# A change to a kernel

A Trainium2 kernel in raw Bass. Each change is traced through the code before it is run; then its result is given, and at the end why.

## The inputs

From the reference program:

~~~python
kernel_name = 'mk_vit_tower_d1_tok_img768_r4_1faef9'
~~~

The reference program's inputs, by name, type and shape:

~~~text
x: float32 [64, 12, 224, 224]
L0_tok_channel_weights: float32 [12, 192]
L0_attn_Wq: float32 [192, 192]
L0_attn_bq: float32 [192]
L0_attn_Wk: float32 [192, 192]
L0_attn_bk: float32 [192]
L0_attn_Wv: float32 [192, 192]
L0_attn_bv: float32 [192]
L0_ffn_w_router: float32 [4, 192]
L0_ffn_gamma1: float32 [192]
L0_ffn_beta1: float32 [192]
L0_ffn_w1: float32 [1344, 192]
L0_ffn_b1: float32 [1344]
L0_ffn_w2: float32 [384, 960]
L0_ffn_b2: float32 [384]
~~~

## The kernel

This version passes the check below. Parts that the changes do not touch are left out, as marked.

~~~python
from contextlib import ExitStack
import numpy as np
import concourse.bass as bass
from concourse import mybir
ALU = mybir.AluOpType
ACT = mybir.ActivationFunctionType
AX = mybir.AxisListType
F32 = mybir.dt.float32
F16 = mybir.dt.float16
C, SIDE, PATCH = 12, 224, 16
GRID = SIDE // PATCH
T = GRID * GRID
HT = T // 2
D = 192
DC = D // 2
E = 4
# ... lines 17 to 21 left out
Z = 2 * C + 1
ZS = Z + 1
U = E * ZS
GRP = 8
QUAD = 4
PAIR = 2
TILES = 3
PLANES = PAIR * C // TILES
PP = PLANES * GRID
XROW = PATCH * SIDE
NX = 3
# ... lines 33 to 40 left out
NRES = 5
# ... lines 42 to 46 left out
for _name, _w in (("ident", 128), ("plane", TILES * PAIR * C), ("mask8", 128), ("one13", 128),
                  ("mask4", 4 * 32 + 4 * 5), ("col8", GRP), ("col4", QUAD), ("rep25", 128), ("rep13", 128),
                  ("rep12", 24), ("mask2", 24), ("emask", 2 * E), ("last", U), ("rowsel", GRID), ("half", 16)):
# ... lines 50 to 52 left out
def constants():
    c = np.zeros((128, NCONST), np.float32)
    def put(name, a):
        a = np.asarray(a, np.float32)
        at, w = CONST[name]
        c[: a.shape[0], at:at + w] = a.reshape(a.shape[0], w)
    p, q = np.arange(128)[:, None], np.arange(128)[None, :]
    put("ident", p == q)
    plane = np.zeros((PP, TILES, PAIR * C))
    for t in range(TILES):
        for r in range(PP):
            plane[r, t, t * PLANES + r // GRID] = 1
    put("plane", plane)
    put("mask8", p // 16 == q // 16)
    put("one13", (p == q) & (p % 16 == 13))
    j = np.arange(148)[None, :]
    put("mask4", np.where(j < 128, p // 32 == j // 32, p // 32 == (j - 128) // 5))
    put("col8", p // 16 == np.arange(GRP)[None, :])
    put("col4", p // 32 == np.arange(QUAD)[None, :])
    put("rep25", (q % 32 == p)[:Z])
    put("rep13", (q % 16 == p)[:13])
    k = np.arange(24)
    put("rep12", (k[None, :] % 12 == np.arange(12)[:, None]))
    put("mask2", k[None, :] // 12 == k[:, None] // 12)
    d = np.arange(DC)[:, None, None] + DC * np.arange(2)[None, :, None]
    put("emask", d < (D >> (E - 1 - np.arange(E)))[None, None, :])
    put("last", (np.arange(U) % ZS == Z)[None, :])
    put("rowsel", p[:PP] % GRID == np.arange(GRID)[None, :])
    put("half", np.full((128, 16), -0.5))
    return c
PIECES = GRID // 2
ROUNDS = -(-CAP // 8)
AHEAD = 3
SETUP_TILES = 3
# ... lines 87 to 101 stand in the diff
    return [start + pace * k for k in range(TILES * PIECES)]
def cost(table, ops):
    return sum(table.get(op[0], 0) for op in ops if op[0] != "fc2" or table is TENSOR or op[3] == FC2 - 1)
def evenly(plan, count, first, end, quiet=(0, 0)):
    room = [0 if quiet[0] <= k < quiet[1] else max(cost(TENSOR, plan[k]) - cost(VECTOR, plan[k]), 0.05)
            for k in range(first, end)]
    upto = np.concatenate([[0], np.cumsum(room)])
    want = (np.arange(count) + 0.5) / count * upto[-1]
    where = np.searchsorted(upto, want, side="right") - 1
    return [first + int(k) for k in where]
def rounds(plan, dg, at):
    credit, r = 0, 0
    while r < ROUNDS:
        credit = min(credit + max(cost(TENSOR, plan[at]) - cost(VECTOR, plan[at]), 0.65), 2)
        if credit > 0:
            plan[at].append(("choose", dg, r))
            credit -= VECTOR["choose"]
            r += 1
        at += 1
    return at
def routing(dg, at, wide=0):
    ops = [(at, ("take", dg)), (at + 1, ("norm1_scale", dg))]
    at += wide / 2
    ops += [(at + 3.5, ("norm1", dg)), (at + 4.5, ("norm1_turn", dg)), (at + 5.5, ("norm1_key", dg)),
            (at + 6.5, ("own_image", dg, 0, 0))]
    at += 7.5
    for i in range(GRP):
        if i + 1 < GRP:
            ops.append((at + 1.2 * i, ("own_image", dg, i + 1, 0)))
        ops.append((at + 1.2 * i, ("first_max", dg, i)))
    at += 1.2 * GRP
    ops += [(at, ("shift1", dg)), (at + 1, ("shift1_turn", dg)), (at + 2, ("shift1_key", dg)),
# ... lines 134 to 136 left out
        slot = at + i + i // QUAD
# ... lines 138 to 151 left out
    ops = [(at, ("turn_u", dg, 0)), (at + 0.5, ("turn_u", dg, 1)), (at + 1, ("project", dg, 0)), (at + 1.7, ("stack", dg, 0))]
# ... lines 153 to 157 left out
def prologue():
    front = []
    pieces = TILES * PIECES
    for m in range(GRP // PAIR):
        for slot, op in pooling(0, m, steadily(pieces * m, 1), True, 1.2 if m == GRP // PAIR - 1 else 7, 2.2):
            if op[0] not in ("pool", "fetch") or (op[0] == "pool" and TILES * m + op[3] >= SETUP_TILES) \
                    or (op[0] == "fetch" and TILES * m + op[3] >= SETUP_TILES):
                front.append((slot, op))
    end = pieces * GRP // PAIR + 3
    first, at = routing(0, end)
    front += first + [(at + 0.5 * r, ("choose", 0, r)) for r in range(ROUNDS)]
    front += [(end + 34.5, ("fuse", 0, 0)), (at - 4.5, ("fuse", 0, 1)), (at + 0.2, ("fuse", 0, 2))]
    front += choosing(0, at + 0.5 * ROUNDS + 1)
    front += pooling(1, 0, steadily(end + 9, 0.95))
    late = pooling(1, 1, steadily(end + 29, 0.65))
    front += [(at + 0.5 * ROUNDS + 1.7 + 0.5 * (op[0] == "tok") if op[0] in ("planes", "tok") else slot, op)
              for slot, op in late]
    plan = [in_order(front + turning(0, at + 0.5 * ROUNDS + 3))] + opening(0, False)
    for slot, op in in_slots(pooling(1, AHEAD - 1, steadily(1, 0.24))):
        if op[0] not in ("planes", "tok"):
            plan[min(slot, len(plan) - 1)].append(op)
    return sum(plan, [])
def opening(dg, tail):
    plan = []
    last = GRP - 1
    for i in range(GRP):
        ops = []
        plan.append(ops)
        if i == 5:
            ops.append(("gate8", dg))
        if i == 0:
            ops += [("project", dg, 1), ("stack", dg, 1)]
        if i == 3:
            ops.append(("project", dg, 2))
        ops.append(("hidden", dg, i))
        if tail:
            if i == 0:
                ops.append(("mix", dg - 1, last, H // QUAD - 1))
            if i == 1:
                ops += [("norm_turn", dg - 1, last, half) for half in range(2)]
            if i == 2:
                ops.append(("norm_back", dg - 1, last))
            if 2 <= i < 2 + FC2 // 2:
                ops += [("fc2", dg - 1, last, k) for k in range(2 * (i - 2), 2 * (i - 2) + 2)]
        if i == 1:
            ops.append(("values", dg, 0))
        if 1 <= i < 7:
            ops += [("peak", dg, 0, h) for h in range(2 * (i - 1), 2 * (i - 1) + 2)]
        if i == 5:
            ops.append(("shift", dg, 0, 0))
    ops.append(("shift", dg, 0, 1))
# ... lines 209 to 214 stand in the diff
TENSOR = {"peak": 0.19, "score": 0.19, "mix": 0.65, "fc2": 0.89, "hidden": 2, "project": 1.33, "values": 0.66,
          "residual": 0.66, "norm_turn": 0.4, "norm_back": 0.34, "shift": 0.2, "turn_u": 0.18, "planes": 1, "tok": 0.15,
          "first_max": 0.66, "first_exp": 0.66, "first_mix": 0.7, "stream": 0.25, "stream_turn": 0.2,
          "stream_norm": 0.5, "norm1_turn": 0.2, "norm1_key": 0.35, "shift1_turn": 0.2, "shift1_key": 0.35}
def body(pool_next, with_next):
    plan = []
    for i in range(GRP):
        fill = [[] for h in range(H)]
        if i:
            fill[2] = [("shift", 0, i, 1)] + fill[2]
            for half in range(2):
                fill[2 + half] = [("norm_turn", 0, i - 1, half)] + fill[2 + half]
            fill[5] = [("norm_back", 0, i - 1)] + fill[5]
            for k in range(FC2):
                fill[FC2_SLOTS[k]] = [("fc2", 0, i - 1, k)] + fill[FC2_SLOTS[k]]
        for h in range(H):
            if (i, h) in RESIDUAL:
                fill[h] = fill[h] + [("residual", 0, RESIDUAL[i, h])]
        if i + 1 < GRP:
            fill[8] = [("shift", 0, i + 1, 0)] + fill[8]
            fill[11] = [("values", 0, i + 1)] + fill[11]
        if i + 2 < GRP:
            fill[3 if i else 0].append(("stack", 0, i + 2))
        if i + 3 < GRP:
            fill[10] = [("project", 0, i + 3)] + fill[10]
        for h in range(H):
            ops = []
            plan.append(ops)
            if i + 1 < GRP:
                ops.append(("peak", 0, i + 1, h))
            ops.append(("score", 0, i, h))
            ops += fill[h]
            if h in (MIX_LAG, QUAD + MIX_LAG):
                ops.append(("mix", 0, i, h // QUAD - 1))
            if i and h == MIX_LAG - 4:
                ops.append(("mix", 0, i - 1, H // QUAD - 1))
    if not with_next:
        plan.append([("mix", 0, GRP - 1, H // QUAD - 1)])
        plan.append([("norm_turn", 0, GRP - 1, half) for half in range(2)])
        plan.append([("norm_back", 0, GRP - 1)])
        plan.append([("fc2", 0, GRP - 1, k) for k in range(FC2)])
        return sum(plan, [])
    plan += opening(1, True)
    front, at = routing(1, TAKE, 2)
    for slot, op in in_slots(front):
        plan[slot].append(op)
    began = int(at)
    at = rounds(plan, 1, began)
# ... lines 263 to 277 stand in the diff
        into = plan[min(slot, len(plan) - 1)]
        peaks_at = [k for k, other in enumerate(into) if other[0] == "peak"]
        into.insert(peaks_at[0] if slot >= H * GRP and peaks_at else len(into), op)
    return sum(plan, [])
def ring_of(op):
    name, key = op[0], op[1:]
    if name == "hidden":
        ks = [("hid", key + (b,)) for b in range(NF // 2)]
        return ks, ks
    if name == "project":
        ks = [("q", key), ("k", key)]
        return ks, ks
    if name == "mix":
        ks = [("O", key)]
        return ks, ks
    if name == "fc2":
        g, i, k = key
        ks = [("B", (g, i))]
        return (ks if k == 0 else []), (ks if k == FC2 - 1 else [])
    if name in ONE_BANK:
        return [(name, key)], [(name, key)]
    return [], []
ONE_BANK = {"planes", "tok", "norm1_turn", "norm1_key", "first_max", "shift1_turn", "shift1_key", "first_exp",
            "first_mix", "stream", "stream_turn", "stream_norm", "gate_rows", "chosen", "turn_u", "residual", "values",
            "shift", "norm_turn", "norm_back"}
def plan_ring(ops):
    place, count, closed_at, open_ = {}, [0] * MISC, [-MISC + s for s in range(MISC)], set()
    for n, op in enumerate(ops):
        opens, closes = ring_of(op)
        for key in opens:
            free = [s for s in range(MISC) if s not in open_]
            slot = min(free, key=lambda s: closed_at[s])
            place[key] = (slot, count[slot])
            count[slot] += 1
            open_.add(slot)
            if key in closes:
                open_.discard(slot)
                closed_at[slot] = 10 * n + 10 + opens.index(key)
        for key in closes:
            if key not in opens:
                open_.discard(place[key][0])
                closed_at[place[key][0]] = 10 * n + 10
    return place, count
LINKS = {"take": 2, "norm1_scale": 2, "norm1": 1, "shift1": 2, "stream": 1, "stream_norm": 2, "gate_logits": 5,
         "gates": 5, "gate_rows": 1, "choose": 2, "weigh": 1, "gate8": 5}
def link_count(op):
    if op[0] == "choose" and op[2] == ROUNDS - 1:
        return 4
    return LINKS.get(op[0], 0)
def bass_vit_tower(nc, x, cw, Wq, bq, Wk, bk, Wv, bv, w_router, gamma, beta, w1, b1, w2, b2, consts, out):
    B = x.shape[0]
    NG = B // GRP
    sections = {"pro": prologue(), "loop": body(True, True), "pen": body(False, True), "last": body(False, False)}
    sections["first"] = []
    rings = {s: plan_ring(ops) for s, ops in sections.items()}
    links = {s: sum(link_count(op) for op in ops) for s, ops in sections.items()}
    ctx = ExitStack()
    with ctx:
        def sb(name, shape, dt=F32):
            return ctx.enter_context(nc.sbuf_tensor(name, shape, dt))
        def sem(name):
            return ctx.enter_context(nc.semaphore(name))
        cst = sb("cst", [128, NCONST])
        def const(name, rows=128):
            at, w = CONST[name]
            return cst[0:rows, at:at + w]
# ... lines 344 to 349 stand in the diff
        wtok = sb("wtok", [HT, 2, GRP, C])
        tmp = sb("tmp", [HT, 2, GRP, 26])
        var = sb("var", [HT, 8, 2 * GRP])
        a_tok = sb("a_tok", [HT, 2, GRP, 32])
        x_tok = sb("x_tok", [HT, 2, GRP, 16])
        aT = sb("aT", [128, T])
        tT = sb("tT", [128, T])
        tm = sb("tm", [128, 2, T])
        nm1 = sb("nm1", [HT, 2, GRP])
        P1 = sb("P1", [HT, QUAD, 2, T])
        uT = sb("uT", [128, T])
        xT = uT
        urec = sb("urec", [HT, 2, QUAD])
        z_tok = sb("z_tok", [HT, 2, GRP, 32])
        zT = sb("zT", [128, GRP // QUAD, T])
        lg = sb("lg", [HT, 2, GRP, 5])
        soft = sb("soft", [HT, 3, 2 * GRP * E])
        red = sb("red", [HT, 3, 2 * GRP])
        prob = sb("prob", [HT, 2, GRP * E])
        rows = sb("rows", [GRP * E, T])
        top8 = sb("top8", [GRP * E, 8])
        sel = sb("sel", [HT, 2, GRP * E])
        cg = sb("cg", [HT, 2 * GRP, E])
        gate8 = sb("gate8", [HT, 2 * GRP, 8])
        zs = sb("zs", [HT, 2 * GRP, ZS])
        UT = sb("UT", [U, GRP, T])
        hid = sb("hid", [128, GRP, NF, T])
        qk16 = sb("qk16", [DC, 2, 4, T], F16)
        qs = sb("qs", [2 * ODD, NSTACK, H // 2, T], F16)
        ks = sb("ks", [2 * ODD, NSTACK, H // 2, T], F16)
        vals = sb("vals", [HT, 2, 2, H, 32])
# ... lines 381 to 418 left out
        w2_sum = both[0:DC, 0:2 * (HID + D)] \
            .rearrange("p (o f) -> p o f", o=2)
        wa_in = Pb[0:DC, :, :, :].rearrange("p a b c -> p (a b c)")[:, 0:3 * 2 * D].rearrange("p (m o d) -> p m o d", m=3, o=2)
        wa_T = UT[0:DC, :, :].rearrange("p i t -> p (i t)")[:, 0:3 * 2 * D].rearrange("p (m o d) -> p m o d", m=3, o=2)
        early = tmp[0:C, :, :, :].rearrange("p a b c -> p (a b c)")
        cw_in = early[:, 0:D]
        cwc = early[:, D:2 * D]
        mean = sb("mean", [Z, 2])
        cwcT = sb("cwcT", [DC, 2, Z])
        QKp = sb("QKp", [DC, 2, 2, 13])
        wr_in = wtok[0:E, :, :, :].rearrange("p a b c -> p (a b c)")
        RT = sb("RT", [DC, 2, E])
        GcT = sb("GcT", [DC, 2, Z])
        gb = sb("gb", [DC, 2, 2])
        GgT = on_tok[0:DC, 1, 0:2 * ZS].rearrange("p (a b) -> p a b", a=2)
        L = UT[0:DC, :, :].rearrange("p i t -> p (i t)")[:, 3 * 2 * D:3 * 2 * D + 2 * U].rearrange("p (c e z) -> p c e z", c=2, e=E)
        b1_in = M[0:1, :]
        b2_in = oT[0:1, :, :].rearrange("p a b -> p (a b)")[:, 0:3 * D].rearrange("p (a b) -> p a b", a=3)
        A_rep = on_tok[0:13, 0, 0:128].rearrange("p (a b) -> p a b", a=8)
        S_rep = soft[0:Z, :, :].rearrange("p a b -> p (a b)")[:, 0:148]
        S12 = on_tok[0:C, 1, 2 * ZS:2 * ZS + 24]
        w_in, w12_in = sem("w_in"), sem("w12_in")
        late_full, late_free = sem("late_full"), sem("late_free")
        cst_in = sem("cst_in")
        zeroed = sem("zeroed")
        zeroed_dve = sem("zeroed_dve")
        turn_full, turn_free = sem("turn_full"), sem("turn_free")
        su_dve, su_pe, su_act, g_zero = sem("su_dve"), sem("su_pe"), sem("su_act"), sem("g_zero")
        bias_in = sem("bias_in")
        misc_full = [sem(f"misc_full{s}") for s in range(MISC)]
        misc_free = [sem(f"misc_free{s}") for s in range(MISC)]
        peak_full, peak_free = sem("peak_full"), sem("peak_free")
# ... lines 451 to 457 stand in the diff
        a_ready, aT_ready, tT_ready = sem("a_ready"), sem("aT_ready"), sem("tT_ready")
        tm_ready = sem("tm_ready")
        max1 = sem("max1")
        x_ready = sem("x_ready")
        P1_ready = sem("P1_ready")
        uT_ready = sem("uT_ready")
        z_ready, zT_ready = sem("z_ready"), sem("zT_ready")
        gates_in, gates_exp = sem("gates_in"), sem("gates_exp")
        prob_ready, sel_rows, sel_ready = sem("prob_ready"), sem("sel_rows"), sem("sel_ready")
        u_ready = sem("u_ready")
        UT_ready = sem("UT_ready")
        hid_ready = sem("hid_ready")
        resid_ready = sem("resid_ready")
        hi_ready, lo_ready = sem("hi_ready"), sem("lo_ready")
        qk_out = sem("qk_out")
        stack_in = [sem(f"stack_in{s}") for s in range(NSTACK)]
        vals_ready = sem("vals_ready")
        peaks_ready = sem("peaks_ready")
        shift_ready = sem("shift_ready")
        shift_in = [sem(f"shift_in{s}") for s in range(2)]
        oT_ready = sem("oT_ready")
        rden_ready, on_ready, onT_ready = sem("rden_ready"), sem("on_ready"), sem("onT_ready")
        gated, fin_ready = sem("gated"), sem("fin_ready")
        out_done = [sem(f"out_done{s}") for s in range(2)]
        link = sem("link")
        waited = sem("waited")
        block = ctx.enter_context(nc.Block())
        class At:
            def __init__(self, section, g):
                self.section, self.g = section, g
                self.place, self.per = rings[section]
                before = {"first": [], "pro": [], "loop": ["pro"], "pen": ["pro"], "last": ["pro", "pen"]}[section]
                self.turns = {"first": 0, "pro": 0, "loop": g, "pen": NG - 2, "last": NG - 2}[section]
                self.base = [sum(rings[s][1][k] for s in before) for k in range(MISC)]
                self.loop_per = rings["loop"][1]
                self.link_base = sum(links[s] for s in before)
                self.links = 0
            def uses(self, key):
                slot, k = self.place[key]
                return slot, self.turns * self.loop_per[slot] + self.base[slot] + k
            def link_at(self, k):
                return self.turns * links["loop"] + self.link_base + self.links + k
        def run(eng, steps):
            def walk(section, g):
                at = At(section, g)
                for op in sections[section]:
                    if op[0] in steps:
                        steps[op[0]](at, g + op[1], *op[1:])
                    at.links += link_count(op)
            walk("pro", 0)
            for g in range(NG - 2):
                walk("loop", g)
            walk("pen", NG - 2)
            walk("last", NG - 1)
# ... lines 512 to 517 stand in the diff
        for m in range(3):
            turns.append(([(wa_in[:, m, o, DC * c:DC * c + DC], DC * (2 * c + o), DC, DC)
                           for c in range(2) for o in range(2)], wa_T[:, m, :, :].rearrange("p c e -> p (c e)")))
        turns.append(([(wr_in[:, DC * c:DC * c + DC], E * c, E, DC) for c in range(2)],
                      RT[:, :, :].rearrange("p c e -> p (c e)")))
        turns.append(([(cwc[:, DC * c:DC * c + DC], C * c, C, DC) for c in range(2)],
                      cwcT[:, :, C:2 * C]))
        turns.append(([(Gc[:, DC * c:DC * c + DC], Z * c, Z, DC) for c in range(2)],
                      GcT[:, :, :].rearrange("p c e -> p (c e)")))
        NT = len(turns)
        late_turns = []
        for c in range(2):
            for f0 in range(0, 11, 4):
                fs = range(f0, min(f0 + 4, 11))
                end = min(128 * (fs[-1] + 1), F1)
                late_turns.append(([(w1_in[0:min(128, F1 - 128 * f), f, DC * c:DC * c + DC], 128 * (f - f0),
                                min(128, F1 - 128 * f), DC) for f in fs], w1T[:, c, 128 * f0:end]))
        for f0 in range(0, NF, 2):
            late_turns.append(([(w2_sum[:, o, 128 * f:128 * f + 128], D * (f - f0) + DC * o, DC, 128)
                           for f in range(f0, f0 + 2) for o in range(2)],
                          w2T[:, f0:f0 + 2, :].rearrange("p f o -> p (f o)")))
        late_turns.append(([(w2_sum[:, o, HID + DC * c:HID + DC * c + DC], D * c + DC * o, DC, DC)
                       for c in range(2) for o in range(2)],
                      w2T[0:DC, NF:NF + 2, :].rearrange("p f o -> p (f o)")))
        @block.sync
        def _(sp):
            for s in [peak_free, score_free, *shift_in, *out_done, qk_out, gated, on_ready, fin_ready]:
                sp.sem_inc(s, ONE)
            sp.dma_start(cst[:, :], consts).then_inc(cst_in, 16)
            for m, w in enumerate((Wq, Wk, Wv)):
                sp.dma_start(wa_in[:, m, :, :], w.rearrange("(o p) d -> p o d", p=DC)).then_inc(w_in, 16)
            sp.dma_start(cw_in[:, :], cw).then_inc(w_in, 16)
# ... lines 550 to 561 left out
            for t in range(NX + 1, NX + SETUP_TILES):
                sp.wait_ge(pooled, t - NX + 1)
                sp.dma_start(xt[:, t % NX, :], x_tile(0, t)).then_inc(x_in[t % NX], 16)
            sp.wait_ge(pooled, TILES * GRP // PAIR - 1)
# ... lines 566 to 605 left out
            run(sp, {"project": project, "stack": stack, "shift": shift, "fc2": fc2})
# ... lines 607 to 609 left out
        def _(pe):
# ... lines 611 to 662 left out
            def fuse(at, G_, dg, part):
# ... lines 664 to 676 left out
                for n4, (f, end) in enumerate(M_PARTS):
# ... lines 678 to 681 left out
                    mm = pe.matmul(o, const("last", 1), b1_in[:, f:end], start=False, stop=True)
                mm.then_inc(su_pe, 1)
            def planes(at, G_, dg, m):
                ps, full = ring(at, "planes", (dg, m))
                pe.wait_ge(masked, 4 * G_ + m + 1)
                for t in range(TILES):
                    mm = pe.matmul(ps[0:PAIR * C, 0:T],
                                   const("plane", PP)[:, PAIR * C * t:PAIR * C * t + PAIR * C],
                                   spread_p[:, t, :, :].rearrange("p a b -> p (a b)"),
                                   start=(t == 0), stop=(t == TILES - 1))
# ... lines 692 to 705 left out
            def norm1_turn(at, G_, dg):
                turn_x(at, ("norm1_turn", (dg,)), a_ready, G_ + 1)
# ... lines 708 to 888 left out
            run(pe, {"fuse": fuse, "planes": planes, "tok": tok, "norm1_turn": norm1_turn, "norm1_key": norm1_key,
# ... lines 890 to 896 left out
        def _(act):
            act.dma_start(xt[:, 0, :], x_tile(0, 0)).then_inc(x_in[0], 16)
            act.wait_ge(w_in, 16 * W_LOADS)
            for t in range(1, NX):
                act.dma_start(xt[:, t, :], x_tile(0, t)).then_inc(x_in[t], 16)
            act.wait_ge(pooled, 1)
            act.dma_start(xt[:, 0, :], x_tile(0, NX)).then_inc(x_in[0], 16)
            for n_, (parts, dst) in enumerate(turns):
                if n_ == NT - 1:
                    act.wait_ge(su_pe, 1)
                    act.copy(QKp[:, :, :, 0:12], banks[0][0:DC, 0:48].rearrange("p (m c k) -> p m c k", m=2, c=2)) \
                        .then_inc(su_act, 1)
                act.wait_ge(turn_full, n_ + 1)
                rows_ = parts[0][3]
                cols = parts[-1][1] + parts[-1][2]
                src = misc_ps[n_ % MISC][0:rows_, 0:cols]
                if len(dst.shape) == 3:
                    src = src.rearrange("p (c e) -> p c e", c=2)
                act.copy(dst, src).then_inc(turn_free, 1)
            def fuse(at, G_, dg, part):
                if part < 2:
                    for n_ in range(LATE_W1 * part, LATE_W1 if part == 0 else len(late_turns)):
                        parts, dst = late_turns[n_]
                        act.wait_ge(late_full, n_ + 1)
                        act.copy(dst, banks[n_ % MISC][0:parts[0][3], 0:parts[-1][1] + parts[-1][2]]).then_inc(late_free, 1)
                    return
                act.wait_ge(su_pe, 10)
                for n4, (f, end) in enumerate(M_PARTS):
                    dst, src = M[:, f:end], banks[n4][0:U, 0:end - f]
                    if f == HID:
                        dst = dst.rearrange("u (m c d h) -> u m c d h", m=2, c=2, d=DH)
                        src = src.rearrange("u (m h c d) -> u m c d h", m=2, c=2, d=DH)
                        act.copy(dst[:, 0], src[:, 0])
                        dst, src = dst[:, 1], src[:, 1]
                    last = act.copy(dst, src)
                last.then_inc(su_act, 1)
            def ring(at, *key):
                slot, k = at.uses(key)
                act.wait_ge(misc_full[slot], k + 1)
# ... lines 936 to 944 stand in the diff
            def evac(dst, src, free, ready, n_):
                act.copy(dst, src).then_inc(ready, 1)
                act.wait_ge(ready, n_)
                act.sem_inc(free, 1)
            def norm1_turn(at, G_, dg):
                ps, free = ring(at, "norm1_turn", (dg,))
                evac(aT[:, :], ps[:, 0:T], free, aT_ready, 2 * G_ + 1)
            def norm1_key(at, G_, dg):
                ps, free = ring(at, "norm1_key", (dg,))
                evac(tT[:, :], ps[:, 0:T], free, tT_ready, 2 * G_ + 1)
            def shift1_turn(at, G_, dg):
                ps, free = ring(at, "shift1_turn", (dg,))
                evac(xT[:, :], ps[:, 0:T], free, aT_ready, 2 * G_ + 2)
            def shift1_key(at, G_, dg):
                ps, free = ring(at, "shift1_key", (dg,))
                act.wait_ge(tm_ready, 2 * GRP * G_ + GRP)
                evac(tT[:, :], ps[:, 0:T], free, tT_ready, 2 * G_ + 2)
            def first_exp(at, G_, dg, i):
                ps, free = ring(at, "first_exp", (dg, i))
                act.activation(P1[:, i % QUAD, :, :].rearrange("p a b -> p (a b)"), ps[0:HT, 0:2 * T], ACT.Exp,
                               scale=float(D) ** -0.5).then_inc(P1_ready, 1)
                act.wait_ge(P1_ready, GRP * G_ + i + 1)
                act.sem_inc(free, 1)
            def first_mix(at, G_, dg, q):
                slot, k = at.uses(("first_mix", (dg, q)))
                act.wait_ge(mixed1, GRP * G_ + QUAD * q + QUAD)
                act.sem_inc(misc_full[slot], 1)
                ps, free = ring(at, "first_mix", (dg, q))
                evac(uT[:, :], ps[:, 0:T], free, uT_ready, 2 * G_ + q + 1)
            def stream_turn(at, G_, dg, q):
                ps, free = ring(at, "stream_turn", (dg, q))
                evac(zT[:, q, :], ps[:, 0:T], free, zT_ready, 2 * G_ + q + 1)
# ... lines 977 to 979 left out
            def residual(at, G_, dg, i):
                ps, free = ring(at, "residual", (dg, i))
                act.wait_ge(fin_ready, GRP * G_ + max(i - NRES + 1, 0) + ONE)
                for h in range(2):
                    last = act.activation(resid[:, i % NRES, h, :], ps[0:HT, D * h:D * h + D], ACT.Identity,
                                          bias=lg[:, h, i, 4:5], scale=var[:, 5, GRP * h + i:GRP * h + i + 1])
                last.then_inc(resid_ready, 1)
# ... lines 987 to 998 left out
                    act.activation(hid[:, i, 2 * b:2 * b + 2, :].rearrange("p a b -> p (a b)"),
                                   ps[:, 0:2 * T], ACT.Gelu).then_inc(free, 1)
            def project(at, G_, dg, i):
                n_ = GRP * G_ + i
                act.wait_ge(qk_out, 16 * n_ + ONE)
                for m in range(2):
                    slot, k = at.uses(("qk"[m], (dg, i)))
                    act.wait_ge(misc_full[slot], k + 1)
                    act.copy(qk16[:, :, 1 + m, :], misc_ps[slot][0:DC, 0:2 * T].rearrange("p (c t) -> p c t", c=2)) \
                        .then_inc(hi_ready, 1)
            def shift(at, G_, dg, i, part):
                n_ = GRP * G_ + i
                ps, free = ring(at, "shift", (dg, i, part))
                act.wait_ge(shift_in[part], 32 * n_ + ONE)
                evac(shiftT[:, part, :], ps[0:6, 0:T], free, shift_ready, 2 * n_ + part + 1)
            def score(at, G_, dg, i, h):
                if h % 2:
                    return
                n_ = GRP * G_ + i
                at_ = (H * i + h) % NP
                act.wait_ge(score_full, H * n_ + h + 2)
                act.activation(Pb[:, at_:at_ + 2, :, :].rearrange("p s a b -> p s (a b)"), score_ps[0:HT, :, 0:2 * T],
                               ACT.Exp, scale=float(DH) ** -0.5).then_inc(score_free, 1)
            def mix(at, G_, dg, i, c):
                n_ = 3 * (GRP * G_ + i) + c
                slot, k = at.uses(("O", (dg, i, c)))
                act.wait_ge(mixed, QUAD * (n_ + 1))
                act.sem_inc(misc_full[slot], 1)
                act.wait_ge(on_ready, 2 * (GRP * G_ + i) + ONE)
                evac(oT[:, c, :], misc_ps[slot][:, 0:T], misc_free[slot], oT_ready, n_ + 1)
            def norm_back(at, G_, dg, i):
                n_ = GRP * G_ + i
# ... lines 1031 to 1037 stand in the diff
                      "hidden": hidden, "project": project, "shift": shift, "score": score, "mix": mix,
                      "norm_back": norm_back})
        @block.vector
        def _(dve):
            def ring(at, *key):
                slot, k_ = at.uses(key)
                dve.wait_ge(misc_full[slot], k_ + 1)
                return misc_ps[slot], misc_free[slot]
            state = [0]
            def chain(at, ins):
                state[0] += 1
                ins.then_inc(link, 1)
                dve.wait_ge(link, at.link_at(state[0]))
            def linked(op, count):
                assert state[0] == count, (op, state[0])
                state[0] = 0
            def pool(at, G_, dg, m, t, p):
                n_ = TILES * m + t
                if p == 0:
                    dve.wait_ge(x_in[n_ % NX], 16 * (TILES * (GRP // PAIR) // NX * G_ + n_ // NX + 1))
                    dve.wait_ge(masked, 4 * G_ + max(m - 1, 0))
                v = xt[:, n_ % NX, :].rearrange("p (k j w) -> p j k w", k=PATCH, w=PATCH)
                last = dve.tensor_reduce(psums[:, m % 2, t, 2 * p:2 * p + 2], v[:, 2 * p:2 * p + 2, :, :],
                                         AX.XY, ALU.add)
                if p == PIECES - 1:
                    last.then_inc(pooled, 1)
            def fuse(at, G_, dg, part):
                if part == 0:
                    dve.wait_ge(w12_in, 16 * W12_LOADS)
                    dve.tensor_tensor(w2_sum, w2_in[:, 0:2, :], w2_in[:, 2:4, :], ALU.add).then_inc(su_dve, 1)
                    dve.tensor_tensor(b2_in[:, 2, :], b2_in[:, 0, :], b2_in[:, 1, :], ALU.add).then_inc(su_dve, 1)
            def tok(at, G_, dg, m):
                ps, free = ring(at, "tok", (dg, m))
                dve.tensor_copy(tok_raw[:, m, :], ps[0:HT, 0:96]).then_inc(free, 1)
            def take(at, G_, dg):
                slot, k_ = at.uses(("tok", (dg, GRP // PAIR - 1)))
                dve.wait_ge(misc_free[slot], k_ + 1)
                v = tok_raw[:, :, :].rearrange("p m (h w x) -> p m h w x", h=2, w=2)
                chain(at, dve.tensor_copy(wtok[:, :, :, :].rearrange("p h (m b) c -> p m h (b c)", b=PAIR),
                                          v[:, :, :, 0, :]))
                for h in range(2):
                    last = dve.tensor_copy(z_tok[:, h, :, 0:C].rearrange("p (m b) c -> p m b c", b=PAIR),
                                           v[:, :, h, 1, :].rearrange("p m (b c) -> p m b c", b=PAIR))
                chain(at, last)
# ... lines 1082 to 1109 left out
            def stream(at, G_, dg, q):
# ... lines 1111 to 1114 left out
                for h in range(2):
                    last = dve.tensor_tensor(z_tok[:, h, i:i + QUAD, C:Z], v[:, h, :, 0:13],
                                             urec[:, h, :].unsqueeze(2).broadcast_to([HT, QUAD, 13]), ALU.mult)
                last.then_inc(z_ready, 1)
# ... lines 1119 to 1121 left out
            def stream_norm(at, G_, dg, q):
# ... lines 1123 to 1125 left out
                for h in range(2):
                    last = dve.tensor_tensor(tmp[:, h, i:i + QUAD, 0:Z],
                                             v[:, h, 0:128].rearrange("p (i c) -> p i c", i=QUAD)[:, :, 0:Z],
                                             z_tok[:, h, i:i + QUAD, 0:Z], ALU.mult)
                chain(at, last)
                chain(at, dve.tensor_reduce(var[:, 3, :].rearrange("p (h i) -> p h i", h=2)[:, :, i:i + QUAD],
                                            tmp[:, :, i:i + QUAD, 0:Z], AX.X, ALU.add))
                for h in range(2):
                    last = dve.tensor_copy(lg[:, h, i:i + QUAD, :],
                                           v[:, h, 128:148].rearrange("p (i e) -> p i e", i=QUAD))
                last.then_inc(free, 1)
# ... lines 1137 to 1193 left out
            def spread(at, G_, dg):
# ... lines 1195 to 1197 left out
                for e in range(E):
                    last = dve.tensor_tensor(u_tok[:, :, e, :], zs[:, :, :],
                                             sv[:, :, e:e + 1].broadcast_to([HT, n_, ZS]), ALU.mult)
                last.then_inc(u_ready, 1)
# ... lines 1202 to 1246 left out
            def fc2(at, G_, dg, i, k_):
                if k_ == FC2 - 1:
# ... lines 1249 to 1251 left out
                    for h in range(2):
                        last = dve.tensor_tensor(
# ... lines 1254 to 1256 left out
                    last.then_inc(gated, 1)
# ... lines 1258 to 1270 left out
            first = At("first", 0)
            for p in range(PIECES):
                pool(first, 0, 0, 0, 0, p)
# ... lines 1274 to 1290 left out
            for p in range(PIECES):
                pool(first, 0, 0, 0, 1, p)
# ... lines 1293 to 1302 left out
            dve.wait_ge(turn_free, NT)
            for c in range(2):
                dve.tensor_scalar(GgT[:, c, 0:Z], GcT[:, c, :], gb[:, 0, c:c + 1], None, ALU.mult)
                done(dve.tensor_copy(GgT[:, c, Z:ZS], gb[:, 1, c:c + 1]))
                last = dve.tensor_tensor(L[:, c, :, :], GgT[:, c, :].unsqueeze(1).broadcast_to([DC, E, ZS]),
                                         const("emask", DC)[:, E * c:E * c + E].unsqueeze(2)
                                         .broadcast_to([DC, E, ZS]), ALU.mult)
            last.then_inc(su_dve, 1)
            for p in range(PIECES):
                pool(first, 0, 0, 0, 2, p)
            dve.wait_ge(su_pe, 9)
            done(dve.tensor_tensor(Abd[:, 0, :], banks[1][:, 0:128], const("mask8"), ALU.mult))
            dve.tensor_tensor(Abd[:, 1, :], Abd[:, 0, :], const("one13"), ALU.add)
            dve.tensor_tensor(WR[:, :], banks[2][:, 128:276], const("mask4"), ALU.mult)
            for j in range(QUAD):
                dve.tensor_scalar(G4[:, j, :], banks[3][:, 128:128 + D], const("col4")[:, j:j + 1], None,
                                  ALU.mult)
            dve.tensor_tensor(WI[:, 0:24], banks[0][0:24, 128:152], const("mask2", 24), ALU.mult)
            dve.tensor_copy(WI[:, 24:48], ident[0:24, 0:24]).then_inc(su_dve, 1)
            run(dve, {"fuse": fuse, "pool": pool, "tok": tok, "take": take, "norm1_scale": norm1_scale, "norm1": norm1,
                      "first_max": first_max, "shift1": shift1, "stream": stream, "stream_norm": stream_norm,
                      "gate_scale": gate_scale, "gate_logits": gate_logits, "gates": gates,
                      "gate_rows": gate_rows, "weigh": weigh, "choose": choose, "chosen": chosen, "spread": spread,
                      "gate8": gates8, "project": project, "peak": peak, "norm_turn": norm_turn, "fc2": fc2})
        @block.gpsimd
        def _(pool_e):
            gp = pool_e
            gp.memset(G, 0.0).then_inc(g_zero, 1)
            gp.memset(ks[ODD // 2:ODD, :, :, :], 1.0)
            gp.memset(ks[ODD + ODD // 2:2 * ODD, :, :, :], 1.0).then_inc(zeroed, 1)
            gp.wait_ge(zeroed, 1)
            gp.wait_ge(cst_in, 16)
# ... lines 1335 to 1341 stand in the diff
                    const("rowsel", PP).unsqueeze(2).broadcast_to([PP, GRID, GRID]), ALU.mult)
                if t == TILES - 1:
                    last.then_inc(masked, 1)
            def rsqrt(G_, n_):
                gp.wait_ge(dve_pow, 3 * G_ + n_)
                gp.tensor_tensor(var[:, 2, :], var[:, 1, :], const("half", HT), ALU.pow).then_inc(gp_pow, 1)
            def norm1_scale(at, G_, dg):
                rsqrt(G_, 1)
            def gate_scale(at, G_, dg):
                rsqrt(G_, 2)
            def gate_logits(at, G_, dg):
                rsqrt(G_, 3)
            def own_image(at, G_, dg, i, second):
                if i == 0:
                    gp.wait_ge(tT_ready, 2 * G_ + second + 1)
                if i >= 2:
                    slot, k_ = at.uses((("first_max", "first_exp")[second], (dg, i - 2)))
                    gp.wait_ge(misc_full[slot], k_ + 1)
                settled(gp)
                gp.tensor_scalar(tm[:, i % 2, :], tT[:, :], const("col8")[:, i:i + 1], 1.0, ALU.mult, ALU.mult) \
                    .then_inc(tm_ready, 1)
            def fc2(at, G_, dg, i, k_):
                if k_ == FC2 - 1:
                    n_ = GRP * G_ + i
                    gp.wait_ge(gated, n_ + 1 + ONE)
                    gp.wait_ge(resid_ready, n_ + 1)
                    gp.tensor_tensor(fin[:, i % 2, :, :], fin[:, i % 2, :, :], resid[:, i % NRES, :, :], ALU.add) \
                        .then_inc(fin_ready, 1)
            run(gp, {"own_row": own_row, "norm1_scale": norm1_scale, "gate_scale": gate_scale,
                     "gate_logits": gate_logits, "own_image": own_image, "fc2": fc2})
_INS = ["x", "L0_tok_channel_weights", "L0_attn_Wq", "L0_attn_bq", "L0_attn_Wk", "L0_attn_bk", "L0_attn_Wv",
        "L0_attn_bv", "L0_ffn_w_router", "L0_ffn_gamma1", "L0_ffn_beta1", "L0_ffn_w1", "L0_ffn_b1",
# ... lines 1374 to 1390 left out
~~~

## The check

Each version is built for the chip and then run in the instruction-level simulator with its race detector on. The run must end, and the outputs must be finite and agree with the reference within bounds. A version can fail by a data race, a semaphore race, a deadlock, NaN or inf, wrong values, a read of memory that it has not written, or a refusal by the build. The simulator fills memory that was never written with NaN and refuses most reads of bytes that still belong to an earlier tile. The race detector takes semaphore waits and drains, with what follows from them, as order. Queue order serves between TensorE's matmuls and transposes, except in the row-tile case below; on another engine it does not order a compute instruction's write after an earlier compute instruction's read, whatever the distance. It also counts as data races, when nothing orders them, two engines on one PSUM bank and 32-partition quadrant, reads included; two matmuls from different row tiles of one tiling mode into one bank and quadrant; and two Pool instructions in which different Q7 cores both read or both write the same 16 partitions, the cores being counted from each operand's start partition. A wait on an engine's compute instruction covers its earlier compute instructions. Most reads of SBUF or PSUM bytes last written under another tensor's name are refused, padding included.

## Change 1, to the kernel above

~~~diff
--- before.py
+++ after.py
@@ -87,15 +87,23 @@
 FC2 = 6
 FC2_SLOTS = (0, 3, 6, 7, 8, 9)
 MIX_LAG = 5
-def pooling(dg, m, at, more=True, turn=1.2, behind=3.5):
-    ops = []
+def pooling(dg, m, at, more=True, turn=1.2, behind=3.5, split=False):
+    ops, row = [], 0
     for t in range(TILES):
-        for p in range(PIECES):
-            slot = at[PIECES * t + p]
-            ops.append((slot, ("pool", dg, m, t, p)))
-        ops.append((slot + 1, ("own_row", dg, m, t)))
+        if split and t == SPLIT:
+            first, until = at[PIECES] + 0.5, at[2 * PIECES - 1] + 1
+            for j in range(GRID):
+                slot = first + (until - first) * j / GRID
+                ops.append((slot, ("window", dg, m, t, j)))
+        else:
+            for p in range(PIECES):
+                slot = at[PIECES * (t - (split and t > SPLIT)) + p]
+                ops.append((slot, ("pool", dg, m, t, p)))
+        row = max(slot + 1, row + 0.1)
+        ops.append((row, ("own_row", dg, m, t)))
         if more or TILES * m + t + NX < TILES * GRP // PAIR:
             ops.append((slot + 2, ("fetch", dg, m, t)))
+    slot = max(slot, until) if split else slot
     ops += [(slot + behind, ("planes", dg, m)), (slot + behind + turn, ("tok", dg, m))]
     return ops
 def steadily(start, pace):
@@ -209,6 +217,7 @@
     return plan
 RESIDUAL = {(0, 5): 0, (0, 8): 1, (1, 5): 2, (1, 8): 3, (2, 5): 4, (2, 8): 5, (3, 11): 6, (4, 2): 7}
 TAKE = 22
+SPLIT = 1
 VECTOR = {"peak": 0.45, "choose": 1.05, "first_max": 0.52, "take": 0.9, "norm1_scale": 0.9, "norm1": 0.8, "shift1": 1,
           "stream": 0.9, "stream_norm": 1.2, "gate_scale": 0.2, "gate_logits": 1.8, "gates": 2, "gate_rows": 0.4,
           "weigh": 0.6, "chosen": 0.3, "spread": 2.2, "project": 1.3, "norm_turn": 0.65, "fc2": 0.75, "gate8": 1.2, "tok": 0.25}
@@ -263,15 +272,15 @@
     quiet = (began, at + 4)
     for slot, op in in_slots(choosing(1, at + 2) + turning(1, at + 4.5)):
         plan[slot].append(op)
-    pieces = TILES * PIECES
+    pieces = (TILES - 1) * PIECES
     at = evenly(plan, pieces * (GRP // PAIR - AHEAD), 0, TAKE - 4)
     front = [(2, ("planes", 1, AHEAD - 1)), (4, ("tok", 1, AHEAD - 1))]
     for m in range(AHEAD, GRP // PAIR):
-        front += pooling(1, m, at[pieces * (m - AHEAD):], pool_next)
+        front += pooling(1, m, at[pieces * (m - AHEAD):], pool_next, split=True)
     if pool_next:
         at = evenly(plan, pieces * AHEAD, TAKE + 1, len(plan) - 3, quiet)
         for m in range(AHEAD):
-            front += pooling(2, m, at[pieces * m:], behind=5)
+            front += pooling(2, m, at[pieces * m:], behind=5, split=True)
     for slot, op in in_slots(front):
         if op[0] in ("planes", "tok") and op[1:] == (2, AHEAD - 1):
             continue
@@ -344,6 +353,7 @@
         ident = const("ident")
         xt = sb("xt", [PP, NX, XROW])
         psums = sb("psums", [PP, 2, TILES, GRID])
+        spent = sb("spent", [PP, GRID, PATCH, PATCH])
         spread_p = sb("spread_p", [PP, TILES, GRID, GRID])
         planesT = sb("planesT", [PAIR * C, T])
         tok_raw = sb("tok_raw", [HT, GRP // PAIR, 96])
@@ -451,7 +461,7 @@
         score_full, score_free = sem("score_full"), sem("score_free")
         mixed, mixed1 = sem("mixed"), sem("mixed1")
         x_in = [sem(f"x_in{s}") for s in range(NX)]
-        pooled, masked = sem("pooled"), sem("masked")
+        pooled, pooled_act, masked = sem("pooled"), sem("pooled_act"), sem("masked")
         planes_out = sem("planes_out")
         tokens_out = sem("tokens_out")
         dve_pow, gp_pow = sem("dve_pow"), sem("gp_pow")
@@ -512,6 +522,16 @@
         def x_tile(G_, t):
             first_plane = (G_ * (GRP // PAIR) + t // TILES) * PAIR * C + (t % TILES) * PLANES
             return x.rearrange("b c (i k) w -> (b c i) (k w)", k=PATCH)[bass.ds(first_plane * GRID, PP), :]
+        def windowed(G_, n_):
+            return n_ % TILES == SPLIT and (G_ > 1 or (G_ == 1 and n_ >= TILES * AHEAD))
+        def done_by(act_too, G_, n_):
+            per = TILES * GRP // PAIR
+            return sum(windowed(*divmod(k, per)) == act_too for k in range(per * G_ + n_ + 1))
+        def wait_pooled(eng, G_, n_):
+            if windowed(G_, n_):
+                eng.wait_ge(pooled_act, done_by(True, G_, n_))
+            else:
+                eng.wait_ge(pooled, done_by(False, G_, n_))
         def settled(eng):
             eng.sem_inc(waited, 1)
         turns = []
@@ -936,9 +956,20 @@
                 return misc_ps[slot], misc_free[slot]
             def fetch(at, G_, dg, m, t):
                 n_ = TILES * m + t
-                act.wait_ge(pooled, 12 * G_ + n_ + 1)
+                wait_pooled(act, G_, n_)
                 over, n_ = divmod(n_ + NX, TILES * GRP // PAIR)
                 act.dma_start(xt[:, n_ % NX, :], x_tile(G_ + over, n_)).then_inc(x_in[n_ % NX], 16)
+            def window(at, G_, dg, m, t, j):
+                n_ = TILES * m + t
+                if j == 0:
+                    act.wait_ge(x_in[n_ % NX], 16 * (TILES * (GRP // PAIR) // NX * G_ + n_ // NX + 1))
+                    act.wait_ge(masked, 4 * G_ + max(m - 1, 0))
+                    act.wait_ge(pooled_act, done_by(True, G_, n_) - 1)
+                v = xt[:, n_ % NX, :].rearrange("p (k j w) -> p j k w", k=PATCH, w=PATCH)
+                last = act.activation(spent[:, j, :, :], v[:, j, :, :], ACT.Identity,
+                                      accum_out=psums[:, m % 2, t, j:j + 1])
+                if j == GRID - 1:
+                    last.then_inc(pooled_act, 1)
             def planes(at, G_, dg, m):
                 ps, free = ring(at, "planes", (dg, m))
                 evac(planesT[:, :], ps[0:PAIR * C, 0:T], free, planes_out, 4 * G_ + m + 1)
@@ -1031,7 +1062,7 @@
                 ps, free = ring(at, "norm_back", (dg, i))
                 act.wait_ge(gated, n_ + ONE)
                 evac(onT[0:DC, :, :].rearrange("p a b -> p (a b)"), ps[0:DC, 0:2 * T], free, onT_ready, n_ + 1)
-            run(act, {"fuse": fuse, "fetch": fetch, "planes": planes, "norm1_turn": norm1_turn,
+            run(act, {"fuse": fuse, "window": window, "fetch": fetch, "planes": planes, "norm1_turn": norm1_turn,
                       "norm1_key": norm1_key, "shift1_turn": shift1_turn, "shift1_key": shift1_key,
                       "first_exp": first_exp, "first_mix": first_mix, "stream_turn": stream_turn,
                       "gate_logits": gate_exp, "turn_u": turn_u, "residual": residual, "values": values,
@@ -1335,7 +1366,7 @@
             def own_row(at, G_, dg, m, t):
                 if t == 0:
                     gp.wait_ge(planes_out, 4 * G_ + m)
-                gp.wait_ge(pooled, 12 * G_ + TILES * m + t + 1)
+                wait_pooled(gp, G_, TILES * m + t)
                 last = gp.tensor_tensor(
                     spread_p[:, t, :, :],
                     psums[:, m % 2, t, :].unsqueeze(1).broadcast_to([PP, GRID, GRID]),
~~~

### Trace

1. The diff, hunk by hunk.
 - `pooling` gains `split`. Tile `t == SPLIT` becomes 14 `window` ops, `own_row` slots become `row`, and the `slot` that feeds `planes` and `tok` becomes `max(slot, until)`.
 - `SPLIT = 1` is added.
 - `body` uses 14 pieces per m instead of 21, and passes `split=True` to both `pooling` calls.
 - New SBUF tensor `spent` [PP,14,16,16] fp32, 14336 bytes per partition.
 - New semaphore `pooled_act`.
 - New helpers `windowed`, `done_by`, `wait_pooled`.
 - ScalarE: `fetch` uses `wait_pooled`, and `window` reads `xt` and writes `spent` and `psums`.
 - `window` is entered in ScalarE's `run` table.
 - GpSimd's `own_row` uses `wait_pooled`.

2. Does `windowed` agree with the plans? The prologue pools G=0 and dg=1 for m=0..2 without split, and `windowed` is false for G=0 and for G=1 with n_<9. The body pools dg=1, m=3 (G=g+1, n_=9..11) and dg=2, m=0..2 (G=g+2≥2) with split. At g=0 the split tile is G=1, n_=10, and 10 % 3 = 1 with 10 ≥ 9, so `windowed` is true. They agree, and in `pen` too (G=NG-1, m=3).

3. Counts. `done_by(True, 1, 10)` = 1, so the first window waits `pooled_act` ≥ 0 and its j=13 raises it to 1. `own_row(1,3,1)` and `fetch` wait for 1. For n_=9, `done_by(False,1,9)` = 12+10 = 22. For n_=11 it is 23, and VectorE's `pooled` goes 22, 23 because tile 10 no longer increments it. G=2, n_=1: `done_by(True)` = 2, so the wait is for 1. Consistent.

4. `spent` is rewritten by each window tile. Within a tile the 14 writes go to distinct j. Across tiles, `act.wait_ge(pooled_act, done_by(True, G_, n_) - 1)` waits for the last instruction of the previous tile, which covers the earlier ones. Nobody reads `spent`. No race there.

5. `psums[:, m % 2, t, j]` was last read by `own_row` of m-2. The wait is `masked` ≥ 4G+max(m-1,0). For m=3 that is 4G+2, so m=0 and m=1 are masked. For m=0 it is 4G, all of the previous group. Closed by that wait. `xt` slot 1 is read after `x_in[1]` ≥ 16*(4G+m+1) and refilled by `fetch` only after `pooled_act`. Closed too.

6. Operands: the input is [PP,16,16] at a row step of 224 elements, the output is contiguous, and the accumulator output is [PP,1] in SBUF. Three dims, fp32, all in SBUF. The Trainium skill's ScalarE page allows an accumulator output that adds fp32 results along the free dim. Space: 14336 bytes are added, but `M`, `w1T`, `Pb` and others are in left-out lines, so no total can be formed.

7. Now the order in the plan, since every engine walks one list. Does `tok(1,3)` still precede `take(1)`? VectorE's `take` holds `slot, k_ = at.uses(("tok", (dg, GRP // PAIR - 1)))` and `dve.wait_ge(misc_free[slot], k_ + 1)`. The increment it needs is in VectorE's own `tok`: `dve.tensor_copy(tok_raw[:, m, :], ...).then_inc(free, 1)`. So in the list `tok(1,3)` must come first.

8. `take` is at slot `TAKE` = 22 by `routing(1, TAKE, 2)`, and it is appended to `plan[22]` before the pooling front is placed. The slot of `tok` is last slot + 3.5 + 1.2, as `pooling(1, m, ..., pool_next, split=True)` keeps `behind=3.5, turn=1.2`. The last slot comes from `evenly(plan, 14, 0, 18)`.

9. Room per bin by hand, tensor cost less vector cost, at least 0.05. With i=0:
 - bins 0-4: 0.38-0.45 → 0.05 each, total 0.25
 - bin 5 (residual, mix): 1.24
 - bins 6, 7: 0.05 each
 - bin 8 (residual, shift): 0.79
 - bin 9 (mix): 0.58
 - bin 10 (project 1.33 against 1.3): 0.05
 - bin 11 (values): 0.59

 That makes 3.60. With i=1:
 - bin 12 (fc2): 0.82
 - bin 13 (mix): 0.58
 - bin 14: 0.05
 - bin 15 (norm_turn, fc2): 0.57
 - bin 16: 0.05
 - bin 17 (norm_back, residual, mix): 1.58

 The total is 7.25, and the sum before bin 17 is 5.67.

10. Before the change the last of 21 pieces wants 20.5/21*7.25 = 7.08, bin 17. Then `planes` is at 20.5 and `tok` at 21.7, bin 21, just ahead of `take` in 22. (`in_slots` is left out. Rounding 21.7 up would put `tok` behind `take` in the passing version, so it must truncate.)

11. After the change the last of 14 wants 13.5/14*7.25 = 6.99, again bin 17. In `pooling`, `until = at[2 * PIECES - 1] + 1` = 18. The tile t=2 uses `at[PIECES * (2 - 1) + p]`, with last slot 17. Then `slot = max(slot, until)` = 18. `planes` goes to 21.5 and `tok` to 22.7. Truncated or rounded, that is bin 22 or 23.

12. Could the insertion still put `tok` ahead of `take` in bin 22? The line is `into.insert(peaks_at[0] if slot >= H * GRP and peaks_at else len(into), op)`. H*GRP = 96, and 22 is below it, so `tok` is appended at `len(into)`, behind `take`. The skip with `continue` covers only (2, AHEAD-1), not (1,3). So VectorE's list reads `take(1)`, then `tok(1,3)`.

13. Can another increment satisfy the wait? `misc_free[slot]` counts one release per ring use, and `plan_ring` gives `tok(1,3)` use k_. The count k_+1 is therefore its own release, and later users of that bank come after it in the ring. `misc_free` is not in SyncE's initial `sem_inc` list. VectorE is in order, so `take` blocks before `tok` is issued, and nothing releases it. Both `loop` and `pen` contain this order, so it is met whatever NG is.

14. Remaining order: `own_row` of t=1 is near 19 and t=2 about 0.1 later, both before `planes` at 21.5. `fetch` stands after the last window. In the dg=2 part, `behind=5` has no `take` after it in the same section, and its last `planes` and `tok` are skipped there and emitted at slots 2 and 4 of the next body. No further fault shows.

15. Weighing: counts, `spent`, `psums` and `xt` are ordered. The certain fault is the self-wait of VectorE: `take(1)` waits for `misc_free` from `tok(1,3)`, which the extra slot from `until` pushed from bin 21 to bin 22, behind it. The unseen space total is a lesser risk of refusal. The forecast is a deadlock in the first body section.

Verdict before the run: it deadlocks (chance of passing: 4 in 100).

### Result

The version deadlocked.

~~~text
DeadlockException: Deadlock detected!
simulate(): machine quiescent with 26 timeline(s) still parked — deadlock:
  core 0 I-13756: parked on SemWait { wait: SyncWait { sync_type: semaphore, id: 124, ant_name: Some("score_full"), wait_mode: sem_ge_imm, wait_value: Some(28), wait_reg: None }, receive_overhead_ns: 8 }
  core 0 I-162: parked on SemWait { wait: SyncWait { sync_type: semaphore, id: 165, ant_name: Some("shift_ready"), wait_mode: sem_ge_imm, wait_value: Some(6), wait_reg: None }, receive_overhead_ns: 0 }
  core 0 I-19733: parked on SemWait { wait: SyncWait { sync_type: semaphore, id: 121, ant_name: Some("misc_free3"), wait_mode: sem_ge_imm, wait_value: Some(27), wait_reg: None }, receive_overhead_ns: 7 }
  core 0 I-2205: parked on SemWait { wait: SyncWait { sync_type: semaphore, id: 123, ant_name: Some("peak_free"), wait_mode: sem_ge_imm, wait_value: Some(20), wait_reg: None }, receive_overhead_ns: 29 }
[cut]
~~~

## Trying a fix

Steps 11 to 13 found it. I-19733, parked on `misc_free3` at 27, is likely VectorE's `take(1)`, ahead of its own `tok(1,3)`; `score_full` 28 is ScalarE's `score` at i=2, h=2, in bin 26, beyond `take`. The message is cut. `slot = max(slot, until)` must go.

~~~diff
--- before.py
+++ after.py
@@ -104,5 +104,4 @@
         if more or TILES * m + t + NX < TILES * GRP // PAIR:
             ops.append((slot + 2, ("fetch", dg, m, t)))
-    slot = max(slot, until) if split else slot
     ops += [(slot + behind, ("planes", dg, m)), (slot + behind + turn, ("tok", dg, m))]
     return ops
~~~

The last piece falls in bin 17, no later than before, so `planes` and `tok` return to 20.5 and 21.7, ahead of `take`. The windows end before slot 18 and `own_row` before 19, so `planes` still follows both. `until` always exceeded the last pool slot by one. The build reached simulation, so space holds. Left are an accumulator or ordering fault that the deadlock hid, and the dg=2 placement, which rests on unprinted lines. Chance of passing: 83 in 100.

The patched version passed the check.

The run confirms that the deadlock is gone and that no space, race or value fault hid behind it; the patched version was not run on a chip. The patch cures the order: `tok` returns to 21.7, 0.3 slot ahead of bin 22. It gives up one slot of slack before `planes` in both split calls and keeps the windows on ScalarE. The truncation and H rest on left-out lines.

## Why change 1 failed

An op that waits for a release made later in its own engine's stream never gets past the wait, unless another increment can bring the semaphore to that count. The rule comes from the code: the release that `take` waits for is `.then_inc(free, 1)` in VectorE's own `tok`.

Before the change the same self-wait was protected only by slots: 17 + 3.5 + 1.2 = 21.7, just under `TAKE` = 22.

A chip would hang too, as the Trainium skill's page on debugging hangs describes for unsatisfiable waits.

The trace in hindsight. The forecast was right. Steps 11 to 13 decided it and hold. Recounted, the room totals 7.25, with 5.67 before bin 17, and the wants 7.08 and 6.99 both land in bin 17.

Step 10 rested on the left-out `in_slots`, inferring that it truncates. The patched version's 21.7 fits that, and 22.7 fails either way. The bin arithmetic takes H as 12 from a left-out line.

Step 6 left the space total open. The run reached the simulator, so the build did not refuse `spent`. The ordering claims of steps 4 and 5 are not settled by the failing run, which stopped early, but the patched version keeps those lines and passes.

To carry over. When a change shifts computed slots in a static plan, recompute the slot of every producer whose release a later op on the same engine waits for, and check that it still comes before that op in the list, the order within one bin included. Where the waits run through several engines, check that they do not close a circle.
